# Graph network stack with layer norm over a dense 4096-node adjacency

A Trainium2 kernel in raw Bass, and a series of changes to it. Each change is traced through the code, then its result is given.

The kernel streams adjacency tiles through `raw` and splits each half tile into a rounded part `a_hi` on the scalar engine and a remainder `a_lo` on the vector engine, in a ring of RING slots. The tensor engine multiplies these parts with the split node features `h_hi` and `h_lo`, accumulating in PSUM. Sweep 0 covers 16 units and forms row and column aggregates together with the degrees; sweeps 1 to 4 each make four groups of 32 steps. The weights, activations, layer norm and residual updates for a finished group are interleaved at fixed step numbers of the next group, and those of the very last group end after the loop. Counting semaphores order the engines against each other: `sub_hi`, `sub_lo` and `sub_used` for the ring, and counters of their own for the other stages.

## The inputs

The reference program's inputs, by name, type and shape:

~~~text
x: float32 [4096, 128]
adj: float32 [4096, 4096]
L0_gnn_W_in: float32 [128, 128]
L0_gnn_W_out: float32 [128, 128]
L1_gnn_W: float32 [128, 128]
L1_gnn_b: float32 [128]
L2_gnn_W: float32 [128, 128]
L2_gnn_b: float32 [128]
L3_gnn_W: float32 [128, 128]
L3_gnn_b: float32 [128]
~~~

## The kernel

This version passes the check below.

~~~python
from contextlib import ExitStack
import concourse.bass as bass
from concourse import mybir
F32 = mybir.dt.float32
F32R = mybir.dt.float32r
ALU = mybir.AluOpType
ACT = mybir.ActivationFunctionType
AX_X = mybir.AxisListType.X
P = 128
EPS = 1e-5
def build_gnn_stack(nc, x, adj, adj_t, w_in, w_out, w1, b1, w2, b2, w3, b3, out):
    NB, D = x.shape[1], x.shape[2]
    assert D == P and NB == 32
    GB = 4
    GW = GB * P
    CB = 2 * GB
    CW = CB * P
    NG = NB // CB
    NQ = NB // GB
    NS = NB
    UNITS = NG * NG
    US = 2 * CB
    SWEEPS = 4
    RING = 8
    S0 = UNITS * US
    ctx = ExitStack()
    with ctx:
        def sb(name, shape, dt=F32):
            return ctx.enter_context(nc.sbuf_tensor(name, shape, dt))
        def sem(name):
            return ctx.enter_context(nc.semaphore(name))
        x_sb = sb("x_sb", [P, NB, D])
        h_hi = [sb(f"h_hi{i}", [P, NB, D], F32R) for i in range(2)]
        h_lo = [sb(f"h_lo{i}", [P, NB, D], F32R) for i in range(2)]
        raw = sb("raw", [P, 4, 2 * CW])
        a_hi = sb("a_hi", [P, RING, CW], F32R)
        a_lo = sb("a_lo", [P, RING, CW], F32R)
        acc = sb("acc", [P, NB * P])
        prod_t = sb("prod_t", [P, 2, GW])
        w_sb = sb("w_sb", [P, 5, D])
        b_sb = sb("b_sb", [P, 3, D])
        ident = sb("ident", [P, P])
        ident_r = sb("ident_r", [P, P], F32R)
        row_part = sb("row_part", [P, NB, NG])
        col_part = sb("col_part", [P, NB, NG])
        deg = sb("deg", [P, 4, CB])
        deg_sum = sb("deg_sum", [P, NB])
        inv = sb("inv", [P, 2, CB])
        d_isqrt = sb("d_isqrt", [P, NB])
        zt = sb("zt", [P, GW])
        act_raw = sb("act_raw", [P, GW])
        stats = sb("stats", [P, GB, 6])
        mv = sb("mv", [P, GB, 2])
        std = sb("std", [P, GB])
        rstd = sb("rstd", [P, GB])
        lnscale = sb("lnscale", [P, GB])
        lnbias = sb("lnbias", [P, GB])
        table_warm = sb("table_warm", [P, 1])
        eps_sb = sb("eps_sb", [P, 1])
        minus_half = sb("minus_half", [P, 1])
        newton = sb("newton", [P, 3, GB])
        banks = [ctx.enter_context(nc.psum_tensor(f"bank{i}", [P, GW], F32)) for i in range(8)]
        out_ps = (banks[0:2], banks[2:4])
        col_ps = banks[4:6]
        z_ps = banks[6:8]
        stats0 = zt[:, 0:6 * NB].rearrange("p (b s) -> p b s", s=6)
        mv0 = zt[:, 256:256 + 2 * NB].rearrange("p (b s) -> p b s", s=2)
        std0, rstd0, bias0 = (zt[:, 384 + i * NB:384 + (i + 1) * NB] for i in range(3))
        x_in = [sem(f"x_in{i}") for i in range(NG)]
        const_in = sem("const_in")
        ident_made = sem("ident_made")
        eps_made = sem("eps_made")
        tile_in = [sem(f"tile_in{i}") for i in range(4)]
        stats0_ready = sem("stats0_ready")
        mv0_ready = sem("mv0_ready")
        std0_ready = sem("std0_ready")
        rstd0_ready = sem("rstd0_ready")
        bias0_ready = sem("bias0_ready")
        sub_hi = sem("sub_hi")
        sub_lo = sem("sub_lo")
        sub_used = sem("sub_used")
        acc_ready = sem("acc_ready")
        prod_ready = sem("prod_ready")
        z_ready = sem("z_ready")
        z_free = sem("z_free")
        zt_ready = sem("zt_ready")
        silu_ready = sem("silu_ready")
        x_upd = sem("x_upd")
        stats_ready = sem("stats_ready")
        mv_ready = sem("mv_ready")
        std_ready = sem("std_ready")
        rstd_ready = sem("rstd_ready")
        newton_done = sem("newton_done")
        lnscale_ready = sem("lnscale_ready")
        lnbias_ready = sem("lnbias_ready")
        act_ready = sem("act_ready")
        h_hi_ready = sem("h_hi_ready")
        h_ready = sem("h_ready")
        deg_step = sem("deg_step")
        dsq_ready = sem("dsq_ready")
        out_done = sem("out_done")
        def n_of0(u, s):
            return u * US + s
        def n_of(sweep, g, s):
            return S0 + ((sweep - 1) * NG + g) * NS + s
        tiles = []
        for u in range(UNITS):
            c, g = u // NG, u % NG
            tiles += [(adj_t, g, c * GB + t) for t in range(GB)] + [(adj, c, g * GB + t) for t in range(GB)]
        for sweep in range(1, SWEEPS + 1):
            tiles += [(adj_t, g, t) for g in range(NG) for t in range(NB // 2)]
        def sub_raw(n):
            return raw[:, n // 2 % 4, n % 2 * CW:(n % 2 + 1) * CW]
        def sub(t, n):
            return t[:, n % RING, :]
        def split_n(sweep, q):
            return (sweep + 1) * NQ + q
        LN_BEFORE = {0: 0, 2: NQ, 3: 2 * NQ}
        SET_OF = {-1: 0, 0: 1, 1: 0, 2: 1, 3: 0}
        W_OF = {1: 2, 2: 2, 3: 3, 4: 4}
        B_OF = {1: 0, 2: 0, 3: 1, 4: 2}
        def z_col(c, half):
            return 2 * c + half if c < NG - 1 else 14 + half
        def z_row(g, half):
            return 6 + 2 * g + half
        def z_of(sweep, q):
            return 16 + (sweep - 1) * NQ + q
        def prod_col(c, half):
            return 2 * c + half
        def prod_of(sweep, q):
            return 2 * NG + (sweep - 1) * NQ + q
        LATER = 8
        AT_PROD, AT_WEIGHTS = (3, 4), (1, 3)
        AT_Z = 5
        AT_SILU = {1: 8, 2: 7}
        AT_STATS = 8
        AT_AFFINE = 11
        AT_HI = {1: 8, 2: 13, 3: 13}
        AT_LO = {1: 9, 2: 14, 3: 14}
        AT_OWN = 20
        COL_PROD, COL_WEIGHTS, COL_DEG, COL_ADD = (3, 4), (1, 3), 2, (5, 7)
        ROW_ACC, ROW_WEIGHTS, ROW_DEG, ROW_ADD = (11, 13), (1, 3), 2, (4, 6)
        ROW_STATS, ROW_STD, ROW_AFFINE, ROW_HI, ROW_LO = (5, 9), (7, 11), (8, 12), (10, 14), (11, 15)
        END_ROW_WEIGHTS, END_COL_WEIGHTS, END_COL_PROD = (1, 2), (3, 5), (3, 4)
        END_ROW_DEG, END_COL_DEG, END_ROW_ADD, END_COL_ADD = 2, 3, (4, 5), (6, 8)
        END_STATS, END_STD, END_AFFINE, END_HI, END_LO = (7, 11), (9, 13), (10, 14), (12, 16), (13, 17)
        END_DSQ = (20, 22, 23)
        FIRST_STATS = {(0, 1): 1, (1, 1): 2, (2, 1): 3}
        FIRST_STD = {(0, 3): 1, (1, 3): 2, (2, 3): 3}
        FIRST_AFFINE = {(0, 4): 1, (1, 4): 2, (2, 4): 3}
        FIRST_HI = {(0, 6): 2, (0, 12): 3, (1, 6): 4, (1, 12): 5, (2, 6): 6, (2, 12): 7}
        FIRST_LO = {(0, 7): 2, (0, 13): 3, (1, 7): 4, (1, 13): 5, (2, 7): 6, (2, 13): 7}
        def halves(at, s):
            return [h for h in range(2) if at[h] == s]
        def late(at, s):
            return [h for h in range(2) if at is not None and at + h * LATER == s]
        def before(sweep, g):
            return (sweep, g - 1) if g else (sweep - 1, NG - 1)
        block = ctx.enter_context(nc.Block())
        @block.sync
        def _(sp):
            def load_x(i):
                sp.dma_start(x_sb[:, i * CB:(i + 1) * CB, :], x[:, i * CB:(i + 1) * CB, :]).then_inc(x_in[i], 16)
            def load_tile(m):
                source, g, t = tiles[m]
                if m >= 4:
                    sp.wait_ge(sub_lo, 2 * (m - 4) + 2)
                sp.dma_start(raw[:, m % 4, :], source[g, t].rearrange("p b n -> p (b n)")).then_inc(tile_in[m % 4], 16)
            load_x(0)
            load_tile(0)
            load_tile(1)
            load_x(1)
            load_tile(2)
            load_tile(3)
            for i in (2, 3):
                load_x(i)
            for i, w in enumerate((w_in, w_out, w1, w2, w3)):
                sp.dma_start(w_sb[:, i, :], w).then_inc(const_in, 16)
            for i, b in enumerate((b1, b2, b3)):
                sp.dma_start(b_sb[:, i, :], b.rearrange("(a n) -> a n", a=1).to_broadcast([P, D])).then_inc(const_in, 16)
            for m in range(4, len(tiles)):
                load_tile(m)
            for q in range(NQ):
                sp.wait_ge(x_upd, 2 * NQ + q + 1)
                sp.dma_start(out[:, GB * q:GB * q + GB, :], x_sb[:, GB * q:GB * q + GB, :]).then_inc(out_done, 16)
            sp.wait_ge(out_done, 16 * NQ)
        @block.gpsimd
        def _(pool):
            pool.memset(eps_sb[:, :], EPS).then_inc(eps_made, 1)
            pool.memset(ident[:, :], 0.0).then_inc(ident_made, 1)
            pool.memset(minus_half[:, :], -0.5)
            pool.wait_ge(ident_made, 1)
            pool.affine_select(out=ident[:, :], in_=ident[:, :], compare_op=ALU.not_equal, fill=1.0,
                               base=0, pattern=[[-1, P]], channel_multiplier=1).then_inc(ident_made, 1)
            for sweep in (2, 3):
                for q in range(NQ):
                    n = LN_BEFORE[sweep] + q
                    pool.wait_ge(mv_ready, n + 1)
                    pool.tensor_tensor(std[:, :], mv[:, :, 1], eps_sb[:, :].to_broadcast([P, GB]), ALU.add)\
                        .then_inc(std_ready, 1)
                    pool.wait_ge(std_ready, n + 1)
                    pool.tensor_tensor(rstd[:, :], std[:, :], minus_half[:, :].to_broadcast([P, GB]), ALU.pow)\
                        .then_inc(rstd_ready, 1)
        @block.scalar
        def _(act):
            act.wait_ge(eps_made, 1)
            act.activation(table_warm[:, :], eps_sb[:, :], ACT.Sqrt)
            def hi(n, accum=None):
                m = n // 2
                if n % 2 == 0:
                    act.wait_ge(tile_in[m % 4], 16 * (m // 4) + 16)
                if n >= RING:
                    act.wait_ge(sub_used, n - RING + 1)
                if accum is None:
                    act.activation(sub(a_hi, n), sub_raw(n), ACT.Copy).then_inc(sub_hi, 1)
                else:
                    act.activation(sub(a_hi, n), sub_raw(n), ACT.Copy, accum_out=accum).then_inc(sub_hi, 1)
            def first_std(i):
                act.wait_ge(mv0_ready, i + 1)
                act.activation(std0[:, i * CB:(i + 1) * CB], mv0[:, i * CB:(i + 1) * CB, 1], ACT.Sqrt,
                               bias=eps_sb[:, 0:1]).then_inc(std0_ready, 1)
            def ln_std(q):
                n = LN_BEFORE[0] + q
                act.wait_ge(mv_ready, n + 1)
                act.activation(std[:, :], mv[:, :, 1], ACT.Sqrt, bias=eps_sb[:, 0:1]).then_inc(std_ready, 1)
            def split_hi(sweep, q):
                m = split_n(sweep, q)
                act.wait_ge(act_ready, m + 1)
                act.activation(h_hi[SET_OF[sweep]][:, GB * q:GB * q + GB, :],
                               act_raw[:, :].rearrange("p (b f) -> p b f", b=GB), ACT.Copy).then_inc(h_hi_ready, 1)
            def first_relu(q):
                act.wait_ge(bias0_ready, GB * q // CB + 1)
                if q > 0:
                    act.wait_ge(h_ready, split_n(-1, q))
                for b in range(GB):
                    n = GB * q + b
                    last = act.activation(act_raw[:, b * D:(b + 1) * D], x_sb[:, n, :], ACT.Relu,
                                          bias=bias0[:, n:n + 1], scale=rstd0[:, n:n + 1])
                last.then_inc(act_ready, 1)
                split_hi(-1, q)
            def ln_relu(sweep, q):
                act.wait_ge(lnbias_ready, LN_BEFORE[sweep] + q + 1)
                act.wait_ge(h_ready, split_n(sweep, q))
                for b in range(GB):
                    last = act.activation(act_raw[:, b * D:(b + 1) * D], x_sb[:, GB * q + b, :], ACT.Relu,
                                          bias=lnbias[:, b:b + 1], scale=lnscale[:, b:b + 1])
                last.then_inc(act_ready, 1)
                split_hi(sweep, q)
            def col_out(c, half):
                act.wait_ge(sub_used, n_of0(c * NG + NG - 1, US - 1) + 1)
                if c > 0:
                    act.wait_ge(z_ready, z_col(c - 1, half) + 1)
                act.activation(prod_t[:, half, :], col_ps[half][:, :], ACT.Copy).then_inc(prod_ready, 1)
            def prod_out(sweep, g, half):
                act.wait_ge(sub_used, n_of(sweep, g, NS - 1) + 1)
                act.wait_ge(z_ready, z_of(sweep, 2 * g + half) - 1)
                act.activation(prod_t[:, half, :], out_ps[g % 2][half][:, :], ACT.Copy).then_inc(prod_ready, 1)
            def silu(sweep, q):
                act.wait_ge(zt_ready, z_of(sweep, q) - 16 + 1)
                if sweep == 1:
                    act.wait_ge(h_ready, split_n(1, q))
                    act.activation(act_raw[:, :], zt[:, :], ACT.Silu).then_inc(act_ready, 1)
                else:
                    act.activation(zt[:, :], zt[:, :], ACT.Silu).then_inc(silu_ready, 1)
            first_std(0)
            first_relu(0)
            first_relu(1)
            for u in range(UNITS):
                c, g = u // NG, u % NG
                for s in range(US):
                    hi(n_of0(u, s), col_part[:, CB * c + s, g:g + 1] if s < CB else row_part[:, CB * g + s - CB, c:c + 1])
                    if (u, s) in FIRST_STD:
                        first_std(FIRST_STD[u, s])
                    if (u, s) in FIRST_HI:
                        first_relu(FIRST_HI[u, s])
                    if c > 0 and g == 0:
                        for half in halves(COL_PROD, s):
                            col_out(c - 1, half)
                    if c == NG - 1 and g > 0:
                        for half in halves(ROW_STD, s):
                            ln_std(2 * (g - 1) + half)
                        for half in halves(ROW_HI, s):
                            ln_relu(0, 2 * (g - 1) + half)
                    if u == 0 and s == 0:
                        act.wait_ge(ident_made, 2)
                        act.activation(ident_r[:, :], ident[:, :], ACT.Copy).then_inc(ident_made, 1)
            for sweep in range(1, SWEEPS + 1):
                for g in range(NG):
                    ps, pg = before(sweep, g)
                    for s in range(NS):
                        hi(n_of(sweep, g, s))
                        if ps == 0:
                            for half in halves(END_COL_PROD, s):
                                col_out(NG - 1, half)
                            for half in halves(END_STD, s):
                                ln_std(2 * pg + half)
                            for half in halves(END_HI, s):
                                ln_relu(0, 2 * pg + half)
                            if s == END_DSQ[1]:
                                act.wait_ge(dsq_ready, 1)
                                act.activation(d_isqrt[:, :], d_isqrt[:, :], ACT.Sqrt).then_inc(dsq_ready, 1)
                            continue
                        for half in halves(AT_PROD, s):
                            prod_out(ps, pg, half)
                        if ps in (1, 2):
                            for half in late(AT_SILU[ps], s):
                                silu(ps, 2 * pg + half)
                        if ps == 1:
                            for half in late(AT_HI[ps], s):
                                split_hi(ps, 2 * pg + half)
                        if ps in (2, 3):
                            for half in late(AT_HI[ps], s):
                                ln_relu(ps, 2 * pg + half)
            for half in range(2):
                prod_out(SWEEPS, NG - 1, half)
        @block.vector
        def _(dve):
            def lo(n):
                dve.wait_ge(sub_hi, n + 1)
                dve.tensor_tensor(sub(a_lo, n), sub_raw(n), sub(a_hi, n).bitcast(F32), ALU.subtract).then_inc(sub_lo, 1)
            def first_stats(i):
                dve.wait_ge(x_in[i], 16)
                for b in range(i * CB, (i + 1) * CB):
                    last = dve.bn_stats(stats0[:, b, :], x_sb[:, b, :])
                last.then_inc(stats0_ready, 1)
                dve.wait_ge(stats0_ready, i + 1)
                for b in range(i * CB, (i + 1) * CB):
                    last = dve.bn_aggr(mv0[:, b, :], stats0[:, b, :])
                last.then_inc(mv0_ready, 1)
            def first_affine(i):
                cols = slice(i * CB, (i + 1) * CB)
                dve.wait_ge(std0_ready, i + 1)
                dve.reciprocal(rstd0[:, cols], std0[:, cols]).then_inc(rstd0_ready, 1)
                dve.wait_ge(rstd0_ready, i + 1)
                dve.scalar_tensor_tensor(out=bias0[:, cols], in0=mv0[:, cols, 0], scalar=-1.0, in1=rstd0[:, cols],
                                         op0=ALU.mult, op1=ALU.mult).then_inc(bias0_ready, 1)
            def split_lo(sweep, q):
                dst = SET_OF[sweep]
                dve.wait_ge(h_hi_ready, split_n(sweep, q) + 1)
                dve.tensor_tensor(h_lo[dst][:, GB * q:GB * q + GB, :],
                                  act_raw[:, :].rearrange("p (b f) -> p b f", b=GB),
                                  h_hi[dst][:, GB * q:GB * q + GB, :].bitcast(F32), ALU.subtract).then_inc(h_ready, 1)
            def ln_stats(sweep, q):
                n = LN_BEFORE[sweep] + q
                for b in range(GB):
                    last = dve.bn_stats(stats[:, b, :], x_sb[:, GB * q + b, :])
                last.then_inc(stats_ready, 1)
                dve.wait_ge(stats_ready, n + 1)
                for b in range(GB):
                    last = dve.bn_aggr(mv[:, b, :], stats[:, b, :])
                last.then_inc(mv_ready, 1)
            def ln_affine(sweep, q):
                n = LN_BEFORE[sweep] + q
                if sweep == 0:
                    dve.wait_ge(std_ready, n + 1)
                    dve.reciprocal(rstd[:, :], std[:, :]).then_inc(rstd_ready, 1)
                    dve.wait_ge(rstd_ready, n + 1)
                    dve.tensor_copy(lnscale[:, :], rstd[:, :]).then_inc(lnscale_ready, 1)
                else:
                    m = 3 * (n - LN_BEFORE[2])
                    dve.wait_ge(rstd_ready, n + 1)
                    dve.tensor_tensor(newton[:, 0, :], rstd[:, :], rstd[:, :], ALU.mult).then_inc(newton_done, 1)
                    dve.tensor_tensor(newton[:, 1, :], rstd[:, :], d_isqrt[:, GB * q:GB * q + GB], ALU.mult)\
                       .then_inc(newton_done, 1)
                    dve.wait_ge(newton_done, m + 1)
                    dve.scalar_tensor_tensor(out=newton[:, 2, :], in0=newton[:, 0, :], scalar=-0.5, in1=std[:, :],
                                             op0=ALU.mult, op1=ALU.mult).then_inc(newton_done, 1)
                    dve.wait_ge(newton_done, m + 3)
                    dve.scalar_tensor_tensor(out=lnscale[:, :], in0=newton[:, 2, :], scalar=1.5, in1=newton[:, 1, :],
                                             op0=ALU.add, op1=ALU.mult).then_inc(lnscale_ready, 1)
                dve.wait_ge(lnscale_ready, n + 1)
                dve.scalar_tensor_tensor(out=lnbias[:, :], in0=mv[:, :, 0], scalar=-1.0, in1=lnscale[:, :],
                                         op0=ALU.mult, op1=ALU.mult).then_inc(lnbias_ready, 1)
            links = [0]
            def link(ins):
                links[0] += 1
                ins.then_inc(deg_step, 1)
                dve.wait_ge(deg_step, links[0])
            def inverse_degree(dst, part):
                link(dve.tensor_reduce(deg[:, 0, :], part, AX_X, ALU.add))
                link(dve.tensor_scalar(deg[:, 1, :], deg[:, 0, :], 0.0, None, ALU.max))
                link(dve.tensor_scalar(deg[:, 2, :], deg[:, 0, :], 0.0, None, ALU.is_le))
                link(dve.tensor_tensor(deg[:, 3, :], deg[:, 1, :], deg[:, 2, :], ALU.add))
                link(dve.reciprocal(dst, deg[:, 3, :]))
            def column_degrees(c):
                dve.wait_ge(sub_hi, n_of0(c * NG + NG - 1, CB - 1) + 1)
                inverse_degree(inv[:, 1, :], col_part[:, CB * c:CB * c + CB, :])
            def row_degrees(g):
                dve.wait_ge(sub_hi, n_of0((NG - 1) * NG + g, US - 1) + 1)
                inverse_degree(inv[:, 0, :], row_part[:, CB * g:CB * g + CB, :])
            def acc_out(c, g, half):
                dve.wait_ge(sub_used, n_of0(c * NG + g, CB - 1) + 1)
                part = acc[:, g * CW + half * GW:g * CW + (half + 1) * GW]
                src = out_ps[g % 2][half][:, :]
                if c == 0:
                    dve.tensor_copy(part, src).then_inc(acc_ready, 1)
                else:
                    dve.tensor_tensor(part, src, part, ALU.add).then_inc(acc_ready, 1)
            def add_scaled(zi, half, block0, which):
                dve.wait_ge(z_ready, zi + 1)
                if zi > 0:
                    dve.wait_ge(z_free, zi)
                for b in range(GB):
                    last = dve.scalar_tensor_tensor(out=x_sb[:, block0 + b, :], in0=z_ps[half][:, b * D:(b + 1) * D],
                                                    scalar=inv[:, which, half * GB + b:half * GB + b + 1],
                                                    in1=x_sb[:, block0 + b, :], op0=ALU.mult, op1=ALU.add)
                last.then_inc(z_free, 1)
            def z_out(sweep, q):
                zi = z_of(sweep, q)
                half = q % 2
                dve.wait_ge(z_ready, zi + 1)
                z4 = z_ps[half][:, :].rearrange("p (b f) -> p b f", b=GB)
                zt4 = zt[:, :].rearrange("p (b f) -> p b f", b=GB)
                if (sweep - 2) * NQ + q > 0:
                    dve.wait_ge(x_upd, (sweep - 2) * NQ + q)
                if sweep in (1, 2):
                    if q > 0 or sweep == 2:
                        dve.wait_ge(act_ready, split_n(1, q if sweep == 1 else NQ))
                    bias = b_sb[:, B_OF[sweep]:B_OF[sweep] + 1, :].to_broadcast([P, GB, D])
                    ins = dve.tensor_tensor(zt4, z4, bias, ALU.add)
                else:
                    for b in range(GB):
                        ins = dve.scalar_tensor_tensor(out=zt[:, b * D:(b + 1) * D], in0=z_ps[half][:, b * D:(b + 1) * D],
                                                       scalar=d_isqrt[:, GB * q + b:GB * q + b + 1],
                                                       in1=b_sb[:, B_OF[sweep], :], op0=ALU.mult, op1=ALU.add)
                ins.then_inc(zt_ready, 1)
                if sweep in (3, 4):
                    dve.wait_ge(zt_ready, zi - 16 + 1)
                    dve.scalar_tensor_tensor(out=x_sb[:, GB * q:GB * q + GB, :], in0=zt4, scalar=0.0,
                                             in1=x_sb[:, GB * q:GB * q + GB, :], op0=ALU.max, op1=ALU.add)\
                       .then_inc(x_upd, 1)
            def x_plus_silu(q):
                dve.wait_ge(silu_ready, q + 1)
                dve.tensor_tensor(x_sb[:, GB * q:GB * q + GB, :], zt[:, :].rearrange("p (b f) -> p b f", b=GB),
                                  x_sb[:, GB * q:GB * q + GB, :], ALU.add).then_inc(x_upd, 1)
            first_stats(0)
            first_affine(0)
            split_lo(-1, 0)
            split_lo(-1, 1)
            for u in range(UNITS):
                c, g = u // NG, u % NG
                for s in range(US):
                    lo(n_of0(u, s))
                    if (u, s) in FIRST_STATS:
                        first_stats(FIRST_STATS[u, s])
                    if (u, s) in FIRST_AFFINE:
                        first_affine(FIRST_AFFINE[u, s])
                    if (u, s) in FIRST_LO:
                        split_lo(-1, FIRST_LO[u, s])
                    for half in halves(ROW_ACC, s):
                        acc_out(c, g, half)
                    if c > 0 and g == 0:
                        if s == COL_DEG:
                            column_degrees(c - 1)
                        for half in halves(COL_ADD, s):
                            add_scaled(z_col(c - 1, half), half, CB * (c - 1) + GB * half, 1)
                    if c == NG - 1 and g > 0:
                        if s == ROW_DEG:
                            row_degrees(g - 1)
                        for half in halves(ROW_ADD, s):
                            add_scaled(z_row(g - 1, half), half, CB * (g - 1) + GB * half, 0)
                        for half in halves(ROW_STATS, s):
                            dve.wait_ge(z_free, z_row(g - 1, half) + 1)
                            ln_stats(0, 2 * (g - 1) + half)
                        for half in halves(ROW_AFFINE, s):
                            ln_affine(0, 2 * (g - 1) + half)
                        for half in halves(ROW_LO, s):
                            split_lo(0, 2 * (g - 1) + half)
            for sweep in range(1, SWEEPS + 1):
                for g in range(NG):
                    ps, pg = before(sweep, g)
                    for s in range(NS):
                        lo(n_of(sweep, g, s))
                        if ps == 0:
                            if s == END_ROW_DEG:
                                row_degrees(pg)
                            if s == END_COL_DEG:
                                column_degrees(NG - 1)
                            for half in halves(END_ROW_ADD, s):
                                add_scaled(z_row(pg, half), half, CB * pg + GB * half, 0)
                            for half in halves(END_COL_ADD, s):
                                add_scaled(z_col(NG - 1, half), half, CB * pg + GB * half, 1)
                            for half in halves(END_STATS, s):
                                dve.wait_ge(z_free, z_col(NG - 1, half) + 1)
                                ln_stats(0, 2 * pg + half)
                            for half in halves(END_AFFINE, s):
                                ln_affine(0, 2 * pg + half)
                            for half in halves(END_LO, s):
                                split_lo(0, 2 * pg + half)
                            if s == END_DSQ[0]:
                                link(dve.tensor_reduce(deg_sum[:, :], row_part[:, :, :], AX_X, ALU.add))
                                dve.tensor_scalar(d_isqrt[:, :], deg_sum[:, :], 1.0, None, ALU.add).then_inc(dsq_ready, 1)
                            if s == END_DSQ[2]:
                                dve.wait_ge(dsq_ready, 2)
                                dve.reciprocal(d_isqrt[:, :], d_isqrt[:, :]).then_inc(dsq_ready, 1)
                                dve.wait_ge(dsq_ready, 3)
                            continue
                        for half in late(AT_Z, s):
                            z_out(ps, 2 * pg + half)
                        if ps in (2, 3):
                            for half in late(AT_STATS, s):
                                if ps == 2:
                                    x_plus_silu(2 * pg + half)
                                dve.wait_ge(x_upd, (ps - 2) * NQ + 2 * pg + half + 1)
                                ln_stats(ps, 2 * pg + half)
                            for half in late(AT_AFFINE, s):
                                ln_affine(ps, 2 * pg + half)
                        if ps in (1, 2, 3):
                            for half in late(AT_LO[ps], s):
                                split_lo(ps, 2 * pg + half)
            for half in range(2):
                z_out(SWEEPS, 2 * (NG - 1) + half)
        @block.tensor
        def _(pe):
            def products(n, hi_w, lo_w, bank, start, stop):
                hi_a, lo_a = sub(a_hi, n), sub(a_lo, n)
                pe.wait_ge(sub_hi, n + 1)
                for weights in (hi_w, lo_w):
                    for half in range(2):
                        pe.matmul(bank[half][:, :], weights, hi_a[:, half * GW:(half + 1) * GW],
                                  start=start and weights is hi_w, stop=False)
                pe.wait_ge(sub_lo, n + 1)
                for half in range(2):
                    last = pe.matmul(bank[half][:, :], hi_w, lo_a[:, half * GW:(half + 1) * GW], start=False, stop=stop)
                last.then_inc(sub_used, 1)
            def weight_product(zi, half, src, w):
                if zi >= 2:
                    pe.wait_ge(z_free if zi < 18 else zt_ready, zi - 1 if zi < 18 else zi - 2 - 16 + 1)
                for b in range(GB):
                    last = pe.matmul(z_ps[half][:, b * D:(b + 1) * D], src[:, b * P:(b + 1) * P], w_sb[:, w, :],
                                     start=True, stop=True)
                last.then_inc(z_ready, 1)
            def col_weights(c, half):
                pe.wait_ge(prod_ready, prod_col(c, half) + 1)
                weight_product(z_col(c, half), half, prod_t[:, half, :], 1)
            def row_weights(g, half):
                pe.wait_ge(acc_ready, 2 * ((NG - 1) * NG + g) + half + 1)
                weight_product(z_row(g, half), half, acc[:, g * CW + half * GW:g * CW + (half + 1) * GW], 0)
            def finish(sweep, g, half):
                pe.wait_ge(prod_ready, prod_of(sweep, 2 * g + half) + 1)
                weight_product(z_of(sweep, 2 * g + half), half, prod_t[:, half, :], W_OF[sweep])
            def identity_product(sweep, g, bank):
                src = SET_OF[sweep - 1]
                for half in range(2):
                    for b in range(GB):
                        for part in (h_hi[src], h_lo[src]):
                            pe.matmul(bank[half][:, b * P:(b + 1) * P], part[:, CB * g + GB * half + b, :], ident_r[:, :],
                                      start=False, stop=False, skip_group_check=True)
            for u in range(UNITS):
                c, g = u // NG, u % NG
                if u >= 2:
                    pe.wait_ge(acc_ready, 2 * (u - 1))
                for s in range(CB):
                    if u == 0 and s % GB == 0:
                        pe.wait_ge(h_ready, s // GB + 1)
                    k = CB * c + s
                    products(n_of0(u, s), h_hi[0][:, k, :], h_lo[0][:, k, :], out_ps[g % 2], s == 0, s == CB - 1)
                    if c > 0 and g == 0:
                        for half in halves(COL_WEIGHTS, s):
                            if c == 1 and half == 0:
                                pe.wait_ge(const_in, 16 * 8)
                            col_weights(c - 1, half)
                    if c == NG - 1 and g > 0:
                        for half in halves(ROW_WEIGHTS, s):
                            row_weights(g - 1, half)
                if c > 0 and g == 0:
                    pe.wait_ge(prod_ready, prod_col(c - 1, 1) + 1)
                for s in range(CB):
                    k = CB * g + s
                    if c == 0 and s % GB == 0:
                        pe.wait_ge(h_ready, k // GB + 1)
                    products(n_of0(u, CB + s), h_hi[0][:, k, :], h_lo[0][:, k, :], col_ps,
                             g == 0 and s == 0, g == NG - 1 and s == CB - 1)
            pe.wait_ge(ident_made, 3)
            for sweep in range(1, SWEEPS + 1):
                hi_set, lo_set = h_hi[SET_OF[sweep - 1]], h_lo[SET_OF[sweep - 1]]
                for g in range(NG):
                    ps, pg = before(sweep, g)
                    bank = out_ps[g % 2]
                    if sweep == 1 and g < 2:
                        pe.wait_ge(acc_ready, 2 * (UNITS - 1 + g))
                    else:
                        pe.wait_ge(prod_ready, prod_of(sweep, 2 * g) - 2)
                    for s in range(NS):
                        if g == 0 and s % GB == 0:
                            pe.wait_ge(h_ready, split_n(sweep - 1, s // GB) + 1)
                        products(n_of(sweep, g, s), hi_set[:, s, :], lo_set[:, s, :], bank, s == 0, s == NS - 1)
                        if sweep >= 3 and s == AT_OWN:
                            identity_product(sweep, g, bank)
                        if ps == 0:
                            for half in halves(END_ROW_WEIGHTS, s):
                                row_weights(pg, half)
                            for half in halves(END_COL_WEIGHTS, s):
                                col_weights(NG - 1, half)
                            continue
                        for half in halves(AT_WEIGHTS, s):
                            finish(ps, pg, half)
            for half in range(2):
                finish(SWEEPS, NG - 1, half)
_INS = ['x', 'adj', 'L0_gnn_W_in', 'L0_gnn_W_out', 'L1_gnn_W', 'L1_gnn_b', 'L2_gnn_W', 'L2_gnn_b',
        'L3_gnn_W', 'L3_gnn_b']
_BLOCKS = 32
def _tiled(a):
    n = a.shape[0]
    return a.reshape(n // 256, 2, 128, n // 1024, 1024).transpose(3, 0, 2, 1, 4)
def kernel(**inputs):
    import numpy as _np
    import concourse.bacc as _bacc
    from concourse import mybir as _mybir
    from concourse.bass_utils import run_bass_kernel_spmd as _run
    laid = {}
    for name in _INS:
        a = _np.asarray(inputs[name])
        if name == 'x':
            laid['x'] = a.reshape(_BLOCKS, 128, 128).transpose(1, 0, 2)
        elif name == 'adj':
            laid['adj'] = _tiled(a)
            laid['adj_t'] = _tiled(a.T)
        else:
            laid[name] = a
    nc = _bacc.Bacc("TRN2", target_bir_lowering=False, num_devices=1)
    arrays, args = {}, []
    for name in laid:
        a = _np.ascontiguousarray(laid[name])
        arrays[f"in_{name}_dram"] = a
        args.append(nc.dram_tensor(f"in_{name}_dram", a.shape, _mybir.dt.from_np(a.dtype), kind="ExternalInput").ap())
    args.append(nc.dram_tensor("out_0_dram", (128, _BLOCKS, 128), _mybir.dt.float32, kind="ExternalOutput").ap())
    build_gnn_stack(nc, *args)
    r = _run(nc, [arrays], core_ids=[0])
    got = _np.asarray(r.results[0]["out_0_dram"]).reshape(128, _BLOCKS, 128)
    return _np.ascontiguousarray(got.transpose(1, 0, 2).reshape(_BLOCKS * 128, 128))
~~~

## The check

Each version is built for the chip and then run in the instruction-level simulator with its race detector on. The run must end, and the outputs must be finite and agree with the reference within bounds. A version can fail by a data race (a PSUM bank conflict among them), a semaphore race, a deadlock, NaN or inf, wrong values, a read of memory that it has not written, or a refusal by the build. The simulator fills memory that was never written with NaN and refuses most reads of bytes that still belong to an earlier tile.

## Change 1, to the kernel above

~~~diff
--- before.py
+++ after.py
@@ -21,8 +21,10 @@
     UNITS = NG * NG
     US = 2 * CB
     SWEEPS = 4
-    RING = 8
+    RING = 4
     S0 = UNITS * US
+    LAST_T = NB // 2 - 1
+    KEPT2 = 2
     ctx = ExitStack()
     with ctx:
         def sb(name, shape, dt=F32):
@@ -35,6 +37,7 @@
         raw = sb("raw", [P, 4, 2 * CW])
         a_hi = sb("a_hi", [P, RING, CW], F32R)
         a_lo = sb("a_lo", [P, RING, CW], F32R)
+        keep = sb("keep", [P, NG, 2 * CW])
         acc = sb("acc", [P, NB * P])
         prod_t = sb("prod_t", [P, 2, GW])
         w_sb = sb("w_sb", [P, 5, D])
@@ -71,6 +74,7 @@
         ident_made = sem("ident_made")
         eps_made = sem("eps_made")
         tile_in = [sem(f"tile_in{i}") for i in range(4)]
+        kept_in = [sem(f"kept_in{i}") for i in range(NG + KEPT2)]
         stats0_ready = sem("stats0_ready")
         mv0_ready = sem("mv0_ready")
         std0_ready = sem("std0_ready")
@@ -104,13 +108,36 @@
         def n_of(sweep, g, s):
             return S0 + ((sweep - 1) * NG + g) * NS + s
         tiles = []
+        place = {}
+        last_of = []
         for u in range(UNITS):
             c, g = u // NG, u % NG
-            tiles += [(adj_t, g, c * GB + t) for t in range(GB)] + [(adj, c, g * GB + t) for t in range(GB)]
+            for t in range(US // 2):
+                n = n_of0(u, 2 * t)
+                source = (adj_t, g, c * GB + t) if t < GB else (adj, c, g * GB + t - GB)
+                stays = t < GB and source[2] == LAST_T
+                for half in range(2):
+                    place[n + half] = (None, g, half) if stays else (len(tiles), None, half)
+                if not stays:
+                    tiles.append(source)
+                    last_of.append(n + 1)
+        S0_TILES = len(tiles)
         for sweep in range(1, SWEEPS + 1):
-            tiles += [(adj_t, g, t) for g in range(NG) for t in range(NB // 2)]
+            for g in range(NG):
+                for t in range(NB // 2):
+                    n = n_of(sweep, g, 2 * t)
+                    stays = g if t == LAST_T else NG + g if t == LAST_T - 1 and g < KEPT2 else None
+                    for half in range(2):
+                        place[n + half] = (None, stays, half) if stays is not None else (len(tiles), None, half)
+                    if stays is None:
+                        tiles.append((adj_t, g, t))
+                        last_of.append(n + 1)
+        def kept(i):
+            return keep[:, i, :] if i < NG else acc[:, (i - NG) * 2 * CW:(i - NG + 1) * 2 * CW]
         def sub_raw(n):
-            return raw[:, n // 2 % 4, n % 2 * CW:(n % 2 + 1) * CW]
+            m, i, half = place[n]
+            tile = raw[:, m % 4, :] if m is not None else kept(i)
+            return tile[:, half * CW:(half + 1) * CW]
         def sub(t, n):
             return t[:, n % RING, :]
         def split_n(sweep, q):
@@ -164,8 +191,11 @@
             def load_tile(m):
                 source, g, t = tiles[m]
                 if m >= 4:
-                    sp.wait_ge(sub_lo, 2 * (m - 4) + 2)
+                    sp.wait_ge(sub_lo, last_of[m - 4] + 1)
                 sp.dma_start(raw[:, m % 4, :], source[g, t].rearrange("p b n -> p (b n)")).then_inc(tile_in[m % 4], 16)
+            def load_kept(i):
+                source = adj_t[i, LAST_T] if i < NG else adj_t[i - NG, LAST_T - 1]
+                sp.dma_start(kept(i), source.rearrange("p b n -> p (b n)")).then_inc(kept_in[i], 16)
             load_x(0)
             load_tile(0)
             load_tile(1)
@@ -178,8 +208,17 @@
                 sp.dma_start(w_sb[:, i, :], w).then_inc(const_in, 16)
             for i, b in enumerate((b1, b2, b3)):
                 sp.dma_start(b_sb[:, i, :], b.rearrange("(a n) -> a n", a=1).to_broadcast([P, D])).then_inc(const_in, 16)
-            for m in range(4, len(tiles)):
+            kept_at = {place[n_of0((NG - 1) * NG + g, CB - 3)][0]: g for g in range(NG)}
+            for m in range(4, S0_TILES):
                 load_tile(m)
+                if m in kept_at:
+                    load_kept(kept_at[m])
+            for m in range(S0_TILES, len(tiles)):
+                load_tile(m)
+                for g in range(KEPT2):
+                    if last_of[m] == n_of(1, g, 2 * LAST_T - 3):
+                        sp.wait_ge(z_ready, z_row(NG - 1, 1) + 1)
+                        load_kept(NG + g)
             for q in range(NQ):
                 sp.wait_ge(x_upd, 2 * NQ + q + 1)
                 sp.dma_start(out[:, GB * q:GB * q + GB, :], x_sb[:, GB * q:GB * q + GB, :]).then_inc(out_done, 16)
@@ -206,9 +245,11 @@
             act.wait_ge(eps_made, 1)
             act.activation(table_warm[:, :], eps_sb[:, :], ACT.Sqrt)
             def hi(n, accum=None):
-                m = n // 2
-                if n % 2 == 0:
+                m, i, half = place[n]
+                if half == 0 and m is not None:
                     act.wait_ge(tile_in[m % 4], 16 * (m // 4) + 16)
+                if half == 0 and m is None and n < n_of(2, 0, 0):
+                    act.wait_ge(kept_in[i], 16)
                 if n >= RING:
                     act.wait_ge(sub_used, n - RING + 1)
                 if accum is None:
~~~

The change halves RING, adds a buffer keep, and holds some adjacency tiles in keep and in acc across sweeps instead of reloading them. Two things are to be checked: whether every read of acc by row_weights is complete before load_kept writes a tile there, and whether with RING at 4 every wait among hi, lo and products can still be met.

`row_weights` reads `acc` on the tensor engine, and its last call is `row_weights(3, 1)` behind the products of s = 2 in sweep 1, g = 0. That call waits for `acc_ready` 32, which covers every `acc_out`, and raises `z_ready` to z_row(3, 1) + 1 = 14. The Trainium skill ("TensorE: Matmul & The Clock Gate") states that matmuls complete in program order, so 14 covers all eight reads. Both loads into `acc` stand behind `sp.wait_ge(z_ready, z_row(NG - 1, 1) + 1)`. That wait follows the load of t = 13, while 14 needs only tiles t = 0 and 1, so it is met.

With RING = 4, `hi(n)` waits for `sub_used` n - 3. A tensor engine halted behind product k therefore lets `hi` run through k + 4. `col_weights` and `finish` halt behind s = 1 and 3 and need copies issued after `hi` at s = 3 and 4, distances 2 and 1; for the last column group `col_weights` halts behind s = 3 and 5, and its copies again follow `hi` at s = 3 and 4. The `h_ready` wait at s = 28 needs a `split_lo` after s = 22 or sooner. `lo` waits only for `sub_hi`. `load_kept(g)` is queued right behind the tile of s = 4, 5, before s = 6 reads it. The halved rings free 2 * 4 * 4096 = 32768 bytes, exactly the size of `keep`.

Verdict: it passes the check.

Result: the version passed the check.

## Change 2, on top of change 1

~~~diff
--- before.py
+++ after.py
@@ -156,7 +156,7 @@
             return 2 * c + half
         def prod_of(sweep, q):
             return 2 * NG + (sweep - 1) * NQ + q
-        LATER = 8
+        LATER, LATER_FIRST = 16, 8
         AT_PROD, AT_WEIGHTS = (3, 4), (1, 3)
         AT_Z = 5
         AT_SILU = {1: 8, 2: 7}
@@ -179,8 +179,8 @@
         FIRST_LO = {(0, 7): 2, (0, 13): 3, (1, 7): 4, (1, 13): 5, (2, 7): 6, (2, 13): 7}
         def halves(at, s):
             return [h for h in range(2) if at[h] == s]
-        def late(at, s):
-            return [h for h in range(2) if at is not None and at + h * LATER == s]
+        def late(at, g, s):
+            return [h for h in range(2) if at + h * (LATER if g else LATER_FIRST) == s]
         def before(sweep, g):
             return (sweep, g - 1) if g else (sweep - 1, NG - 1)
         block = ctx.enter_context(nc.Block())
@@ -344,13 +344,13 @@
                         for half in halves(AT_PROD, s):
                             prod_out(ps, pg, half)
                         if ps in (1, 2):
-                            for half in late(AT_SILU[ps], s):
+                            for half in late(AT_SILU[ps], g, s):
                                 silu(ps, 2 * pg + half)
                         if ps == 1:
-                            for half in late(AT_HI[ps], s):
+                            for half in late(AT_HI[ps], g, s):
                                 split_hi(ps, 2 * pg + half)
                         if ps in (2, 3):
-                            for half in late(AT_HI[ps], s):
+                            for half in late(AT_HI[ps], g, s):
                                 ln_relu(ps, 2 * pg + half)
             for half in range(2):
                 prod_out(SWEEPS, NG - 1, half)
@@ -536,18 +536,18 @@
                                 dve.reciprocal(d_isqrt[:, :], d_isqrt[:, :]).then_inc(dsq_ready, 1)
                                 dve.wait_ge(dsq_ready, 3)
                             continue
-                        for half in late(AT_Z, s):
+                        for half in late(AT_Z, g, s):
                             z_out(ps, 2 * pg + half)
                         if ps in (2, 3):
-                            for half in late(AT_STATS, s):
+                            for half in late(AT_STATS, g, s):
                                 if ps == 2:
                                     x_plus_silu(2 * pg + half)
                                 dve.wait_ge(x_upd, (ps - 2) * NQ + 2 * pg + half + 1)
                                 ln_stats(ps, 2 * pg + half)
-                            for half in late(AT_AFFINE, s):
+                            for half in late(AT_AFFINE, g, s):
                                 ln_affine(ps, 2 * pg + half)
                         if ps in (1, 2, 3):
-                            for half in late(AT_LO[ps], s):
+                            for half in late(AT_LO[ps], g, s):
                                 split_lo(ps, 2 * pg + half)
             for half in range(2):
                 z_out(SWEEPS, 2 * (NG - 1) + half)
~~~

The change moves second-half work in the sweeps to 16 steps after the first half, keeping 8 steps where g is 0, and passes g to late. Two things are to be checked: whether split_lo for the last blocks of a sweep precedes the h_ready wait at s = 28 without a circular wait under RING = 4, and whether zt, act_raw and mv are each consumed before their next write.

With g = 0 the distance stays 8, so `split_lo(ps, 7)` follows `lo` at s = 9 + 8 = 17 for ps = 1 and at 14 + 8 = 22 for ps = 2, 3. `lo` at s = 22 needs `hi` at 22, which under RING = 4 needs the products of s = 18. Up to there the tensor engine has asked for block groups 0 to 4 only. Those come from g = 1 to 3 of the preceding sweep, where the last slot is 14 + 16 = 30, below NS = 32. So the count for s = 28 arrives without needing any product from s = 28 on.

In sweep 1 after its first call `z_out` waits for `act_ready` split_n(1, q), and in sweep 2 for split_n(1, NQ), so the previous `silu` of sweep 1 has read `zt`; from the second call of sweep 2 on it also waits for `x_upd`, the update that reads `zt`. Every refill of `act_raw` after the first waits for `h_ready` of the preceding `split_lo`. For `mv` the vector order is stats 8, affine 11, stats 24, affine 27, or 8, 11, 16, 19 when g is 0. `ln_affine` waits for `rstd_ready`, hence for the GPSIMD read of `mv`. The vector queue is strict FIFO (the Trainium skill, "PSUM — Partial Sum Buffer"), so the `stats_ready` wait before `bn_aggr` covers the `lnbias` read queued ahead.

Verdict: it passes the check.

Result: the version passed the check.

## Change 3, to the kernel above

~~~diff
--- before.py
+++ after.py
@@ -143,7 +143,7 @@
         ROW_STATS, ROW_STD, ROW_AFFINE, ROW_HI, ROW_LO = (5, 9), (7, 11), (8, 12), (10, 14), (11, 15)
         END_ROW_WEIGHTS, END_COL_WEIGHTS, END_COL_PROD = (1, 2), (3, 5), (3, 4)
         END_ROW_DEG, END_COL_DEG, END_ROW_ADD, END_COL_ADD = 2, 3, (4, 5), (6, 8)
-        END_STATS, END_STD, END_AFFINE, END_HI, END_LO = (7, 11), (9, 13), (10, 14), (12, 16), (13, 17)
+        END_STATS, END_STD, END_AFFINE, END_HI, END_LO = (7, 9), (9, 13), (10, 14), (12, 16), (13, 17)
         END_DSQ = (20, 22, 23)
         FIRST_STATS = {(0, 1): 1, (1, 1): 2, (2, 1): 3}
         FIRST_STD = {(0, 3): 1, (1, 3): 2, (2, 3): 3}
~~~

The change issues ln_stats for half 1 of the last block group after lo at s = 9 instead of s = 11. Two things are to be checked: whether the z_free count that precedes this ln_stats is reached by add_scaled calls issued earlier, and whether every read of mv for half 0, by ln_std and by ln_affine, comes before bn_aggr writes mv for half 1.

The wait before this `ln_stats` is `dve.wait_ge(z_free, z_col(NG - 1, half) + 1)`, which is 15 + 1 = 16 for half 1. `END_COL_ADD` is (6, 8), so the `add_scaled` that brings `z_free` to 16 is issued at s = 8, one step ahead on the same queue. It needs `z_ready` 16 from `col_weights(3, 1)` behind the products of s = 5. The count is reached.

Block group 6 has its `mv` written at s = 7. Its readers are `ln_std(6)`, on the scalar engine behind `hi` at s = 9, and `ln_affine(0, 6)`, on the vector engine at s = 10. `bn_aggr` for group 7 now follows `lo` at s = 9. `lo` has seen `sub_hi` for s = 9, but that increment belongs to `hi`, which is queued ahead of `ln_std(6)`. `z_free` and `stats_ready` are raised by the vector engine itself. The first wait on `std_ready` 7 is at s = 10.

No line therefore orders the scalar engine's read of `mv` before the write, and the two race. The mean that `ln_affine(0, 6)` reads one step later is also already replaced, but the race lies at the write before it.

Verdict: it fails with a data race.

Result: the version failed with a data race.

~~~text
RaceCondition: Single-core race (core 0)
WRITE(mv) without proper synchronization with prior op READ(mv) which is Activation instruction #357, but this WRITE is only synchronized with Activation instructions through #356.
Prior Instruction I-1735 : ACT Activation wait:S[mv_ready]>=7 out=[dt.float32@std_set:[[4, 128], [1, 4]]] in=[dt.float32@mv_set+1:[[8, 128], [2, 4]], dt.float32@eps_sb_set:[[1, 128], [1, 1]], 1, 0] func=ActivationFunctionType.Sqrt  update:S[std_ready]++1
Current Instruction I-4300 : DVE BNStatsAggregate wait:S[stats_ready]>=8 out=[dt.float32@mv_set:[[8, 128], [1, 2]]] in=[dt.float32@stats_set:[[24, 128], [1, 6]]] 
~~~

## Change 4, to the kernel above

~~~diff
--- before.py
+++ after.py
@@ -435,12 +435,12 @@
                                   x_sb[:, GB * q:GB * q + GB, :], ALU.add).then_inc(x_upd, 1)
             first_stats(0)
             first_affine(0)
-            split_lo(-1, 0)
-            split_lo(-1, 1)
             for u in range(UNITS):
                 c, g = u // NG, u % NG
                 for s in range(US):
                     lo(n_of0(u, s))
+                    if u == 0 and s == 0:
+                        split_lo(-1, 0)
                     if (u, s) in FIRST_STATS:
                         first_stats(FIRST_STATS[u, s])
                     if (u, s) in FIRST_AFFINE:
~~~

The change removes both split_lo calls before the vector engine's unit loop and issues split_lo(-1, 0) after the first lo instead. Two things are to be checked: whether h_ready can reach the count that first_relu(1) awaits without needing a later hi on the scalar engine, and whether every block group of h_lo[0] is written in the order that the split_n counts assume.

Before its unit loop the scalar engine runs `first_std(0)`, `first_relu(0)` and `first_relu(1)`; `hi(0)` comes after all three. `first_relu(1)` holds `act.wait_ge(h_ready, split_n(-1, q))`, which is `h_ready` >= 1. The only source of the first increment is `split_lo(-1, 0)`, which the vector engine now issues behind `lo(0)`. `lo(0)` starts with `dve.wait_ge(sub_hi, n + 1)`, that is `sub_hi` >= 1, and only `hi(0)` raises it to 1. The circle is closed: `hi(0)` stands behind `first_relu(1)`, that behind `split_lo(-1, 0)`, that behind `lo(0)`, and that behind `hi(0)`. `sub_hi` and `h_ready` both stay at 0. The tensor engine waits for `h_ready` 1 before its first product, and the sync engine waits for `sub_lo` 2 before `load_tile(4)`.

As to the order of the block groups, `split_lo(-1, 1)` is now issued nowhere, since `FIRST_LO` begins with group 2. `h_lo[0]` would keep blocks 4 to 7 unwritten, and `first_relu(2)`, at (0, 6), would wait for `h_ready` 2 in vain. That point lies behind `hi(0)`, so the first circle stops the kernel before it.

Verdict: it deadlocks.

Result: the version deadlocked.

~~~text
DeadlockException: Deadlock detected!
simulate(): machine quiescent with 42 timeline(s) still parked — deadlock:
  core 0 I-3316: parked on SemWait { wait: SyncWait { sync_type: semaphore, id: 116, ant_name: Some("sub_hi"), wait_mode: sem_ge_imm, wait_value: Some(1), wait_reg: None }, receive_overhead_ns: 7 }
  core 0 I-3318: parked on DeviceAcquire { device: Engine { engine: DVE, component: WAIT_STAGE }, role: OTHER, parts: DeviceParts { mask: 65535, mode: 0 } }
  core 0 I-3320: parked on DeviceAcquire { device: Engine { engine: DVE, component: WAIT_STAGE }, role: OTHER, parts: DeviceParts { mask: 65535, mode: 0 } }
  core 0 I-3322: parked on DeviceAcquire { device: Engine { engine: DVE, component: WAIT_STAGE }, role: OTHER, parts: DeviceParts { mask: 65535, mode: 0 } }
[cut]
~~~
